# A change to a kernel

A Trainium2 kernel in raw Bass. Each change is traced through the code before it is run; then its result is given, and at the end why.

## The inputs

From the reference program:

~~~python
kernel_name = 'mk_lm_tower_d1_tok_ids512_r4_daef56'
~~~

The reference program's inputs, by name, type and shape:

~~~text
x: int32 [16, 256]
fside_BS_position: float32 [16, 256]
L0_tok_embeddings: float32 [3072, 128]
L0_tok_centers: float32 [3072]
L0_tok_log_variances: float32 [3072]
L0_attn_W_DQ: float32 [128, 64]
L0_attn_W_UQ: float32 [64, 256]
L0_attn_W_QR: float32 [64, 256]
L0_attn_W_DKV: float32 [128, 128]
L0_attn_W_UK: float32 [128, 64]
L0_attn_W_UV: float32 [128, 128]
L0_attn_W_KR: float32 [128, 64]
L0_attn_W_VR: float32 [128, 512]
L0_attn_W_O: float32 [512, 128]
L0_attn_q_ln_w: float32 [64]
L0_attn_kv_ln_w: float32 [128]
L0_attn_q_head_norm_w: float32 [64]
L0_attn_k_head_norm_w: float32 [64]
L0_ffn_w1: float32 [64, 128, 256]
L0_ffn_b1: float32 [64, 256]
L0_ffn_w2: float32 [64, 256, 128]
L0_ffn_b2: float32 [64, 128]
L0_ffn_router_w: float32 [128, 64]
L0_ffn_router_b: float32 [64]
~~~

## The kernel

This version passes the check below. Parts that the changes do not touch are left out, as marked.

~~~python
from contextlib import ExitStack
import numpy as np
import concourse.bass as bass
from concourse import mybir
F32 = mybir.dt.float32
F32R = mybir.dt.float32r
I32 = mybir.dt.int32
ACT = mybir.ActivationFunctionType
ALU = mybir.AluOpType
AX = mybir.AxisListType
P = 128
BATCH, SEQ, DIM = 16, 256, 128
TOKENS = BATCH * SEQ
TILES = TOKENS // P
CENTERS = 3072
CHUNKS = CENTERS // P
TOPK = 10
CHR_JUMP = 2.0
HEADS, KV, HD, DN, DR = 8, 2, 64, 32, 32
GROUP = HEADS // KV
LQ, LKV = 64, 128
EXPERTS, HIDDEN, ACTIVE = 64, 256, 42
DROPPED = EXPERTS - ACTIVE
RMS_EPS = 1e-6
LN_EPS = 1e-5
MARK = -3.0e38
MASKED = -1.0e30
GT = 512
GROUPS = 4
SWEEP_TOKENS = GROUPS * GT
SWEEPS = TOKENS // SWEEP_TOKENS
# ... lines 32 to 38 stand in the diff
NH = HEADS + KV
def after(eng, sem, value):
    if not isinstance(value, int) or value > 0:
        eng.wait_ge(sem, value)
def hold(eng, sem, value):
    eng.wait_ge(sem, value)
    if not isinstance(value, int):
        eng.nop(nofuse=True)
def chain(eng, sem, done):
    count = [done]
    def mark(instruction):
        instruction.then_inc(sem, 1)
        count[0] = count[0] + 1
    def settle():
        hold(eng, sem, count[0])
    def link(instruction):
        mark(instruction)
        settle()
    return mark, settle, link
def chained(eng, sem, done):
    return chain(eng, sem, done)[2]
def repeat(eng, step, n, body=2):
    for t in range(body):
        step(t, t)
    with eng.Fori(1, n // body) as i:
        for b in range(body):
            step(i * body + b, b)
def in_range(t, n):
    return not isinstance(t, int) or 0 <= t < n
# ... lines 68 to 73 stand in the diff
        h = keep("h", [P, TILES, DIM])
        ident = keep("ident", [P, P])
        ones_row = keep("ones_row", [1, P])
        mv = keep("mv", [P, TILES, 2])
        rstd = keep("rstd", [P, TILES])
        with ExitStack() as attention:
            def part(name, shape, dt=F32):
                return attention.enter_context(nc.sbuf_tensor(name, shape, dt))
            w = {
                "latent": part("w_latent", [P, C_COLS]),
# ... lines 84 to 93 left out
                "cos": part("cos2", [P, SEQ // P, DR]),
                "sin": part("sin2", [P, SEQ // P, DR]),
            }
            causal = part("causal", [P, P])
            w_loaded = attention.enter_context(nc.semaphore("w_loaded"))
            with ExitStack() as tower:
                flag = tower.enter_context(nc.sbuf_tensor("flag", [1, 1], I32))
                e = embed_buffers(nc, tower)
                npos = tower.enter_context(nc.sbuf_tensor("npos", [P, TILES], F32))
# ... lines 103 to 111 stand in the diff
                ss = mid.enter_context(nc.sbuf_tensor("ss", [P, TILES, 2], F32))
                hs = mid.enter_context(nc.sbuf_tensor("hs", [P, TILES, NH], F32))
                with ExitStack() as first:
                    c_raw = first.enter_context(nc.sbuf_tensor("c_raw", [P, TILES, C_COLS], F32))
                    project(nc, h, ident, w, w_loaded, mv, rstd, c_raw, ss)
                    heads(nc, ident, w["q"], w["kv"], w["cos"], w["sin"], c_raw, ss, qk, v_all, hs)
                attend(nc, h, ident, causal, w["out"], w["k_scale"], qk, v_all, hs, mv)
        with ExitStack() as last:
            x_hi = last.enter_context(nc.sbuf_tensor("x_hi", [P, TOKENS], F32R))
# ... lines 121 to 126 left out
def load_attention(sp, w, loaded, w_dq, w_uq, w_qr, w_dkv, w_uk, w_uv, w_kr, w_vr, w_o, q_ln, kv_ln, q_hn, k_hn,
                   rope_cos, rope_sin):
    def load(to, source):
        sp.dma_start(to, source).then_inc(loaded, 16)
# ... lines 131 to 151 left out
    for c in range(2):
        at = slice(c * half, (c + 1) * half)
        load(w["cos"][:, :, at], rope_cos.rearrange("(t p) d -> p t d", p=P))
        load(w["sin"][:, :, at], rope_sin[c].rearrange("(t p) d -> p t d", p=P))
    assert len(issued) == LOADS_OF_ATTENTION
def embed_buffers(nc, ctx):
    def sb(name, shape):
        return ctx.enter_context(nc.sbuf_tensor(name, shape, F32))
    return {
# ... lines 161 to 246 stand in the diff
        z_ready = sem("z_ready")
        gauss_ready = sem("gauss_ready")
        sel_step = sem("sel_step")
        fin_step = sem("fin_step")
        chosen = sem("chosen")
        turned = sem("turned")
# ... lines 253 to 271 stand in the diff
                if in_range(t, TILES):
                    after(act, chosen, t - (RING - 1))
                    act.activation(z[:, r, :], cent[:], ACT.Square, bias=npos[:, bass.ds(t, 1)]).then_inc(squared, 1)
            def exponential(t, r):
                if in_range(t, TILES):
                    act.wait_ge(z_ready, t + 1)
                    act.activation(gauss[:, r, :], z[:, r, :], ACT.Exp).then_inc(gauss_ready, 1)
            def copy_out(t, k):
                if in_range(t, TILES):
                    act.wait_ge(turned, t * PARTS + (k + 1))
                    after(act, product, (t - 1) * PARTS + (k + 1))
                    act.activation(gauss_t[:, k], ps_t[k][:], ACT.Copy).then_inc(copied, 1)
# ... lines 284 to 297 stand in the diff
            engine_program(act, body)
        @block.gpsimd
        def _(pool):
            def step(t, r):
# ... lines 302 to 364 stand in the diff
                link(dve.match_replace(z[:, r, :], top_a[:], z[:, r, :], MARK))
                link(dve.max(top_b[:], z[:, r, :]))
                link(dve.memset(top_b[:, TOPK - 8:8], MARK))
                link(dve.match_replace(z[:, r, :], top_b[:], z[:, r, :], MARK))
                dve.scalar_tensor_tensor(out=gauss[:, r, :], in0=z[:, r, :], scalar=MARK, in1=gauss[:, r, :],
# ... lines 370 to 378 stand in the diff
                    link(dve.reciprocal(rsum[:, ro:ro + 1], wsum[:, ro:ro + 1]))
                    dve.wait_ge(product, (done + 1) * PARTS)
                    link(dve.tensor_scalar(h[:, done, :], ps_h[:, ro % 2, 0:DIM], rsum[:, ro:ro + 1], None, ALU.mult))
# ... lines 382 to 403 stand in the diff
            def turn(t, r, k):
                if in_range(t, TILES):
                    pe.wait_ge(chosen, t + 1)
                    after(pe, copied, (t - 1) * PARTS + (k + 1))
                    for c in range(PC):
                        at = (k * PC + c) * P
                        last = pe.transpose(ps_t[k][:, c, :], gauss[:, r, at:at + P], ident[:])
                    last.then_inc(turned, 1)
            def multiply(t, b, k):
                if in_range(t, TILES):
                    if k == 0:
                        after(pe, tile_done, t - 1)
                    pe.wait_ge(copied, t * PARTS + (k + 1))
                    for c in range(PC):
                        last = pe.matmul(ps_h[:, b, 0:DIM], gauss_t[:, k, c, :], table[:, k * PC + c, :],
                                         start=(k == 0 and c == 0), stop=(k == PARTS - 1 and c == PC - 1))
                    last.then_inc(product, 1)
            def step(t, r):
                for k in range(PARTS):
# ... lines 423 to 437 stand in the diff
        def sb(name, shape, dt=F32):
            return ctx.enter_context(nc.sbuf_tensor(name, shape, dt))
        def sem(name):
            return ctx.enter_context(nc.semaphore(name))
        vr_t = sb("vr_t", [P, GROUP, DIM])
        ps_vr = ctx.enter_context(nc.psum_tensor("ps_vr", [P, GROUP, P], F32))
        ps_m = ctx.enter_context(nc.psum_tensor("ps_m", [P, 512], F32))
        vr_turned = sem("vr_turned")
# ... lines 446 to 460 left out
        turned = sem("p_turned")
# ... lines 462 to 464 left out
        squared = sem("p_squared")
        block = ctx.enter_context(nc.Block(name="project"))
        @block.scalar
        def _(act):
            act.wait_ge(var_eps, 1)
            act.activation(root[:], shifted[:], ACT.Sqrt).then_inc(rooted, 1)
            def copy_latents(t, b):
                if in_range(t, TILES):
                    act.wait_ge(projected, t + 1)
                    act.activation(c_raw[:, t, :], ps_c[:, b, 0:C_COLS], ACT.Copy).then_inc(c_copied, 1)
            def step(t, b):
                act.wait_ge(turned, t + 1)
                act.activation(x_t[:, b, :], ps_x[:, b, 0:P], ACT.Copy).then_inc(x_copied, 1)
                copy_latents(t - 1, 1 - b)
# ... lines 479 to 481 left out
        def _(dve):
            dve.tensor_scalar(shifted[:], mv[:, :, 1], LN_EPS, None, ALU.add).then_inc(var_eps, 1)
# ... lines 484 to 491 left out
            dve.tensor_copy(w["latent"][:, C_RES:C_COLS], ps_m[:, 0:DIM]).then_inc(w_ready, 1)
            dve.wait_ge(rooted, 1)
            dve.reciprocal(rstd[:], root[:]).then_inc(rstd_ready, 1)
            dve.wait_ge(rstd_ready, 1)
            def finish(t):
                if in_range(t, TILES):
                    hold(dve, c_copied, t + 1)
                    for k, at in enumerate((slice(C_Q, C_KV), slice(C_KV, C_KR))):
                        dve.scalar_tensor_tensor(out=junk[:, at], in0=c_raw[:, t, at], scalar=1.0,
                                                 in1=c_raw[:, t, at], op0=ALU.mult, op1=ALU.mult,
                                                 accum_out=ss[:, t, k:k + 1])
                    dve.tensor_tensor(h[:, t, :], h[:, t, :], c_raw[:, t, C_RES:C_COLS], ALU.add
                                      ).then_inc(squared, 1)
            def norm(t, r):
                if in_range(t, TILES):
                    after(dve, turned, t - (XN - 1))
                    dve.tensor_scalar(xn[:, r, :], h[:, t, :], mv[:, t, 0:1], rstd[:, bass.ds(t, 1)], ALU.subtract,
                                      ALU.mult).then_inc(normed, 1)
            def step(t, r):
                norm(t, r)
                after(dve, squared, t - 3)
                finish(t - 3)
# ... lines 514 to 517 left out
        def _(pe):
# ... lines 519 to 528 left out
            def product(t, b):
# ... lines 530 to 533 left out
            def step(t, r):
                b = r % 2
                pe.wait_ge(normed, t + 1)
                after(pe, x_copied, t - 1)
                pe.transpose(ps_x[:, b, 0:P], xn[:, r, :], ident[:]).then_inc(turned, 1)
                if not isinstance(t, int) or t >= 1:
                    product(t - 1, 1 - b)
            repeat(pe, step, TILES, XN)
            product(TILES - 1, 1)
def heads(nc, ident, w_q, w_kv, cos2, sin2, c_raw, ss, qk, v_all, hs):
    with ExitStack() as ctx:
        def sb(name, shape, dt=F32):
            return ctx.enter_context(nc.sbuf_tensor(name, shape, dt))
        def sem(name):
            return ctx.enter_context(nc.semaphore(name))
# ... lines 549 to 563 left out
        turned = sem("c_turned")
# ... lines 565 to 569 left out
        squares = sem("squares")
        head_sums = sem("head_sums")
        block = ctx.enter_context(nc.Block(name="heads"))
        half = DR // 2
        @block.scalar
        def _(act):
# ... lines 576 to 593 left out
            def step(t, r):
                b = r % 2
                if in_range(t, TILES):
                    act.wait_ge(turned, t + 1)
                    act.activation(c_t[0:LQ, b, 0:P], ps_ct[0:LQ, b, 0:P], ACT.Copy)
                    act.activation(c_t[:, b, P:2 * P], ps_ct[:, b, P:2 * P], ACT.Copy).then_inc(c_copied, 1)
                norm(t + 2, b)
                copy_out(t - 1, 1 - b)
# ... lines 602 to 608 left out
        def _(dve):
# ... lines 610 to 639 left out
        def _(pool):
            def step(t, b):
                pool.wait_ge(roped, t + 1)
                after(pool, head_sums, t - 1)
                pool.tensor_tensor(sq[:, b], qk[:, t], qk[:, t], ALU.mult).then_inc(squares, 1)
            repeat(pool, step, TILES)
        @block.tensor
        def _(pe):
            def product(t, b):
# ... lines 649 to 654 left out
            def step(t, b):
                pe.wait_ge(normed, t + 1)
                if not isinstance(t, int) or t >= 2:
                    hold(pe, c_copied, t - 1)
                pe.transpose(ps_ct[0:LQ, b, 0:P], cn[:, b, 0:LQ], ident[:])
                pe.transpose(ps_ct[:, b, P:2 * P], cn[:, b, LQ:], ident[:]).then_inc(turned, 1)
                if not isinstance(t, int) or t >= 1:
                    product(t - 1, 1 - b)
            repeat(pe, step, TILES)
            product(TILES - 1, 1)
def attend(nc, h, ident, causal, w_out, k_scale, qk, v_all, hs, mv):
    UNITS = 2 * BATCH
    with ExitStack() as ctx:
        def sb(name, shape, dt=F32):
            return ctx.enter_context(nc.sbuf_tensor(name, shape, dt))
        def sem(name):
            return ctx.enter_context(nc.semaphore(name))
# ... lines 672 to 684 left out
        stats = sb("a_stats", [P, 6])
        mvt = sb("a_mvt", [P, 2])
# ... lines 687 to 708 left out
        mixed = sem("mixed")
# ... lines 710 to 713 left out
        block = ctx.enter_context(nc.Block(name="attend"))
        def blocks_before(u, r):
            whole = u // 2 if isinstance(u, int) else (u - r % 2) // 2
# ... lines 717 to 722 left out
        def _(act):
# ... lines 724 to 743 left out
            def exps(u, r):
                if in_range(u, UNITS):
                    keys = (r % 2 + 1) * P
                    act.wait_ge(max_ready, u + 1)
                    for n in range(HEADS):
                        last = act.activation(sm[:, r, n, 0:keys], sm[:, r, n, 0:keys], ACT.Exp,
                                              bias=neg_max[:, r, n:n + 1], accum_out=rowsum[:, r, n:n + 1])
# ... lines 751 to 763 left out
        def _(pool):
# ... lines 765 to 776 left out
            def step(u, r):
                norm_qk(u, r)
                copy_v(u - 2, (r - 2) % 4)
# ... lines 780 to 783 left out
        def _(dve):
# ... lines 785 to 820 left out
            def statistics(u):
                if in_range(u, UNITS):
                    link = chained(dve, mv_step, u * 3)
# ... lines 824 to 842 left out
        def _(pe):
# ... lines 844 to 874 left out
            def mix(u, r, turning):
# ... lines 876 to 929 left out
    QUADS = TILES // QT
    with ExitStack() as ctx:
        def sb(name, shape, dt=F32):
            return ctx.enter_context(nc.sbuf_tensor(name, shape, dt))
        def sem(name):
            return ctx.enter_context(nc.semaphore(name))
# ... lines 936 to 949 left out
        left = sb("left", [P, QT, EXPERTS])
        low = sb("low", [P, QT, 8])
# ... lines 952 to 963 left out
        turned = sem("r_turned")
# ... lines 965 to 978 left out
        block = ctx.enter_context(nc.Block(name="route"))
# ... lines 980 to 1013 left out
            def step(q, b):
                copy_x(q, b)
                act.wait_ge(d1_ready, q + 1)
                act.activation(e1[:], d1[:], ACT.Exp).then_inc(exp_one, 1)
                copy_comb(q - 1, 1 - b)
                act.wait_ge(d2_ready, q + 1)
                act.activation(e2[:], d2[:], ACT.Exp, scale=-1.0).then_inc(exp_two, 1)
# ... lines 1021 to 1023 left out
        def _(pool):
            def step(q, b):
                pool.wait_ge(hi_ready, q + 1)
                pool.tensor_tensor(x_lo[:, cols(q)], x_s[:, b], x_hi[:, cols(q)].bitcast(F32), ALU.subtract
                                   ).then_inc(x_used, 1)
            repeat(pool, step, QUADS)
            for r in range(SPLIT_EARLY):
                split_weights(pool, f, r, r, 32)
# ... lines 1032 to 1085 left out
            def step(q, b):
                if not isinstance(q, int) or q > 0:
                    hold(dve, comb_ready, q)
                probabilities(q, b)
                choose(q, b)
# ... lines 1091 to 1120 left out
            def step(q, r):
                turn_x(q, r % 2)
                logit(q, r % 2)
                turn_comb(q - 1, (r - 1) % 2)
# ... lines 1125 to 1127 left out
    def sb(name, shape, dt=F32):
        return ctx.enter_context(nc.sbuf_tensor(name, shape, dt))
    def sem(name):
        return ctx.enter_context(nc.semaphore(name))
# ... lines 1132 to 1158 left out
        row = self.comb_rows[bass.ds(EXPERTS - 1 - e, 1), bass.ds(w * SWEEP_TOKENS, SWEEP_TOKENS)]
# ... lines 1160 to 1170 left out
    RING = LAG
# ... lines 1172 to 1177 left out
        def sb(name, shape, dt=F32):
            return ctx.enter_context(nc.sbuf_tensor(name, shape, dt))
        def sem(name):
            return ctx.enter_context(nc.semaphore(name))
# ... lines 1182 to 1189 left out
        ps_h = ctx.enter_context(nc.psum_tensor("f_ps_h", [P, 2, HC, GT], F32))
# ... lines 1191 to 1201 left out
        stored = sem("stored")
        block = ctx.enter_context(nc.Block(name="experts"))
# ... lines 1204 to 1396 left out
~~~

## The check

Each version is built for the chip and then run in the instruction-level simulator with its race detector on. The run must end, and the outputs must be finite and agree with the reference within bounds. A version can fail by a data race, a semaphore race, a deadlock, NaN or inf, wrong values, a read of memory that it has not written, or a refusal by the build. The simulator fills memory that was never written with NaN and refuses most reads of bytes that still belong to an earlier tile. The race detector takes semaphore waits and drains, with what follows from them, as order. Queue order serves between TensorE's matmuls and transposes, except in the row-tile case below; on another engine it does not order a compute instruction's write after an earlier compute instruction's read, whatever the distance. It also counts as data races, when nothing orders them, two engines on one PSUM bank and 32-partition quadrant, reads included; two matmuls from different row tiles of one tiling mode into one bank and quadrant; and two Pool instructions in which different Q7 cores both read or both write the same 16 partitions, the cores being counted from each operand's start partition. A wait on an engine's compute instruction covers its earlier compute instructions. Most reads of SBUF or PSUM bytes last written under another tensor's name are refused, padding included.

## Change 1, to the kernel above

~~~diff
--- before.py
+++ after.py
@@ -32,7 +32,12 @@
 WRING = 4
 SPLIT_EARLY = 2
 PARTS = 2
-CLASSES = 4
+BLOCKS = 24
+SLOTS = 256
+SLOT_TILES = BLOCKS * SLOTS // P
+SPILL = BLOCKS * SLOTS
+ROWS = SPILL + TOKENS
+QUAD = 4
 LOADS_OF_ATTENTION = 7 + 6 * KV + 4
 C_Q, C_KV, C_KR, C_COLS = 0, LQ, LQ + LKV, LQ + LKV + KV * DR + DIM
 C_RES = C_COLS - DIM
@@ -68,6 +73,8 @@
 def lm_tower(nc, tok, pos, emb, centers, logvar, w_dq, w_uq, w_qr, w_dkv, w_uk, w_uv, w_kr, w_vr, w_o,
              q_ln, kv_ln, q_hn, k_hn, w1, b1, w2, b2_rev, router_rev, router_b_rev, rope_cos, rope_sin, out):
     comb_rows = nc.dram_tensor("comb_rows", [EXPERTS, TOKENS], F32, kind="Internal").ap()
+    by_slot = nc.dram_tensor("by_slot", [ROWS, P], F32, kind="Internal").ap()
+    mixed_rows = nc.dram_tensor("mixed_rows", [ROWS, DIM], F32, kind="Internal").ap()
     with ExitStack() as whole:
         def keep(name, shape, dt=F32):
             return whole.enter_context(nc.sbuf_tensor(name, shape, dt))
@@ -103,9 +110,9 @@
                 def load_weights(sp):
                     return load_attention(sp, w, w_loaded, w_dq, w_uq, w_qr, w_dkv, w_uk, w_uv, w_kr, w_vr, w_o,
                                           q_ln, kv_ln, q_hn, k_hn, rope_cos, rope_sin)
-                setup(nc, tok, pos, centers, logvar, emb, e, ident, ones_row, causal, npos)
-                embed(nc, e, h, ident, npos, mv, flag, False, load_weights)
-                embed(nc, e, h, ident, npos, mv, flag, True, None)
+                embed_by_block(nc, tok, pos, centers, logvar, emb, e, h, ident, ones_row, causal, npos, mv, flag,
+                               by_slot, mixed_rows, load_weights)
+                embed_general(nc, e, h, ident, npos, mv, flag)
             with ExitStack() as mid:
                 qk = mid.enter_context(nc.sbuf_tensor("qk", [P, TILES, NH, HD], F32))
                 v_all = mid.enter_context(nc.sbuf_tensor("v_all", [P, TILES, KV * HD], F32))
@@ -161,86 +168,371 @@
         "cent": sb("cent", [P, CENTERS]),
         "neg_prec": sb("neg_prec", [P, CENTERS]),
         "table": sb("table", [P, CHUNKS, DIM]),
-        "z": sb("z", [P, 4, CENTERS]),
-        "gauss": sb("gauss", [P, 4, CENTERS]),
-        "gauss_t": sb("gauss_t", [P, PARTS, CHUNKS // PARTS, P]),
-        "cent_in": ctx.enter_context(nc.semaphore("cent_in")),
-        "logvar_in": ctx.enter_context(nc.semaphore("logvar_in")),
-        "table_in": ctx.enter_context(nc.semaphore("table_in")),
     }
-def setup(nc, tok, pos, centers, logvar, emb, e, ident, ones_row, causal, npos):
+def embed_by_block(nc, tok, pos, centers, logvar, emb, e, h, ident, ones_row, causal, npos, mv, flag, by_slot,
+                   mixed_rows, load_weights):
+    QUADS = TILES // QUAD
+    LOADS = SLOT_TILES // QUAD
+    HRING = 3
+    table = e["table"]
     with ExitStack() as ctx:
         def sb(name, shape, dt=F32):
-            return ctx.enter_context(nc.sbuf_tensor(name, shape, dt))
+            return ctx.enter_context(nc.sbuf_tensor("b_" + name, shape, dt))
         def sem(name):
-            return ctx.enter_context(nc.semaphore(name))
+            return ctx.enter_context(nc.semaphore("b_" + name))
         tok_rows = sb("tok_rows", [TILES, P], I32)
         pos_rows = sb("pos_rows", [TILES, P])
         tok_f = sb("tok_f", [TILES, P])
         abs_rows = sb("abs_rows", [TILES, P])
-        ps_pos = ctx.enter_context(nc.psum_tensor("ps_pos", [P, 512], F32))
+        tok_all = sb("tok_all", [BLOCKS, TOKENS], I32)
+        is_block = sb("is_block", [BLOCKS, TOKENS])
+        blocks = sb("blocks", [BLOCKS, 2, P])
+        block_exp = sb("block_exp", [BLOCKS, P])
+        edges = sb("edges", [BLOCKS, 3])
+        edge_diag = sb("edge_diag", [BLOCKS, 3, BLOCKS])
+        zeros = sb("zeros", [P, P])
+        ones = sb("ones", [P, P])
+        earlier = sb("earlier", [P, P])
+        block_id = sb("block_id", [P, BLOCKS])
+        block_col = sb("block_col", [BLOCKS, 1])
+        spill = sb("spill", [P, TILES])
+        goes_on = sb("goes_on", [P, BLOCKS, TILES])
+        tokpos = sb("tokpos", [P, 2, TILES])
+        own = sb("own", [P, BLOCKS, TILES])
+        counts = sb("counts", [P, BLOCKS])
+        rank = sb("rank", [P, BLOCKS, TILES])
+        place = sb("place", [P, TILES])
+        known = sb("known", [P, TILES])
+        held = sb("held", [P, TILES])
+        slot = sb("slot", [P, TILES])
+        dest = sb("dest", [P, TILES], I32)
+        square = sb("square", [P, 2, QUAD, P])
+        z = sb("z", [P, 2, QUAD, P])
+        left = sb("left", [P, QUAD, P])
+        top_a = sb("top_a", [P, QUAD, 8])
+        top_b = sb("top_b", [P, TILES, 8])
+        gauss = sb("gauss", [P, TILES, P])
+        wsum = sb("wsum", [P, TILES])
+        rsum = sb("rsum", [P, TILES])
+        far = sb("far", [P, BLOCKS, TILES])
+        beyond = sb("beyond", [P, BLOCKS, TILES])
+        nearest = sb("nearest", [P, TILES])
+        doubt = sb("doubt", [P, TILES])
+        doubts = sb("doubts", [P, 1])
+        gauss_s = sb("gauss_s", [P, SLOT_TILES, P])
+        gauss_t = sb("gauss_t", [P, 2, QUAD * P])
+        mixed = sb("mixed", [P, HRING, QUAD, DIM])
+        stats = sb("stats", [P, QUAD, 6])
+        ps_g = ctx.enter_context(nc.psum_tensor("b_ps_g", [P, 4, 512], F32))
+        ps_a = ctx.enter_context(nc.psum_tensor("b_ps_a", [P, 512], F32))
+        ps_b = ctx.enter_context(nc.psum_tensor("b_ps_b", [P, 512], F32))
         rows_in = sem("rows_in")
-        zeroed = sem("zeroed")
+        tok_in = sem("tok_in")
+        blocks_in = sem("blocks_in")
+        table_in = sem("table_in")
+        wide_in = sem("wide_in")
+        cleared = sem("cleared")
+        consts = sem("consts")
         masks = sem("masks")
-        posf = sem("posf")
+        found_block = sem("found_block")
+        block_expd = sem("block_expd")
+        blocks_ready = sem("blocks_ready")
+        edges_ready = sem("edges_ready")
+        edges_spread = sem("edges_spread")
         abs_ready = sem("abs_ready")
-        pos_t = sem("pos_t")
-        block = ctx.enter_context(nc.Block(name="setup"))
+        pos_turned = sem("pos_turned")
+        npos_ready = sem("npos_ready")
+        counted = sem("counted")
+        based = sem("based")
+        dest_ready = sem("dest_ready")
+        step_done = sem("step_done")
+        gathered = sem("gathered")
+        squared = sem("squared")
+        z_ready = sem("z_ready")
+        gauss_ready = sem("gauss_ready")
+        chosen = sem("chosen")
+        scattered = sem("scattered")
+        slots_in = [sem(f"slots_in{k}") for k in range(LOADS)]
+        turned = sem("turned")
+        copied = sem("copied")
+        mixed_ready = sem("mixed_ready")
+        mixed_copied = sem("mixed_copied")
+        stored = sem("stored")
+        rows_back = [sem(f"rows_back{q}") for q in range(QUADS)]
+        doubts_ready = sem("doubts_ready")
+        flag_summed = sem("flag_summed")
+        block = ctx.enter_context(nc.Block(name="by_block"))
+        edges_at = slice(BLOCKS, BLOCKS + 3 * BLOCKS)
+        def of_tile(q, k):
+            return ps_g[:, 2 * (q % 2) + k // 2, (k % 2) * 2 * P:(k % 2 + 1) * 2 * P]
         @block.sync
         def _(sp):
             sp.dma_start(tok_rows[:], tok.rearrange("b (t p) -> (b t) p", p=P)).then_inc(rows_in, 16)
             sp.dma_start(pos_rows[:], pos.rearrange("b (t p) -> (b t) p", p=P)).then_inc(rows_in, 16)
-            for to, row, there in ((e["cent"], centers, e["cent_in"]), (e["neg_prec"], logvar, e["logvar_in"])):
-                sp.dma_start(to[:], row.rearrange("(a n) -> a n", a=1).broadcast_to([P, CENTERS])).then_inc(there, 16)
-            sp.dma_start(e["table"][:], emb.rearrange("(c p) d -> p c d", p=P)).then_inc(e["table_in"], 16)
+            sp.dma_start(tok_all[:], tok.rearrange("(a b) s -> a (b s)", a=1).broadcast_to([BLOCKS, TOKENS])
+                         ).then_inc(tok_in, 16)
+            sp.dma_start(blocks[:, 0, :], centers.rearrange("(b j) -> b j", j=P)).then_inc(blocks_in, 16)
+            sp.dma_start(blocks[:, 1, :], logvar.rearrange("(b j) -> b j", j=P)).then_inc(blocks_in, 16)
+            sp.wait_ge(consts, 3)
+            sp.dma_start(by_slot[0:SPILL, :].rearrange("(s p) d -> p s d", p=P),
+                         zeros[:].unsqueeze(1).broadcast_to([P, SLOT_TILES, P])).then_inc(cleared, 16)
+            sp.dma_start(table[:], emb.rearrange("(c p) d -> p c d", p=P)).then_inc(table_in, 16)
+            load_weights(sp)
+            for to, row in ((e["cent"], centers), (e["neg_prec"], logvar)):
+                sp.dma_start(to[:], row.rearrange("(a n) -> a n", a=1).broadcast_to([P, CENTERS])
+                             ).then_inc(wide_in, 16)
+            sp.wait_ge(scattered, 16 * TILES)
+            for i in range(LOADS):
+                at = slice(i * QUAD * P, (i + 1) * QUAD * P)
+                sp.dma_start(gauss_s[:, i * QUAD:(i + 1) * QUAD, :],
+                             by_slot[at, :].rearrange("(s p) d -> p s d", p=P)).then_inc(slots_in[i], 16)
+            for i in range(LOADS):
+                at = slice(i * QUAD * P, (i + 1) * QUAD * P)
+                sp.wait_ge(mixed_copied, i + 1)
+                sp.dma_start(mixed_rows[at, :].rearrange("(s p) d -> p s d", p=P), mixed[:, i % HRING]
+                             ).then_inc(stored, 16)
+            sp.wait_ge(wide_in, 32)
         @block.gpsimd
         def _(pool):
-            pool.memset(ident[:], 0.0).then_inc(zeroed, 1)
-            pool.memset(causal[:], 0.0).then_inc(zeroed, 1)
-            pool.memset(ones_row[:], 1.0).then_inc(zeroed, 1)
-            pool.wait_ge(zeroed, 3)
+            pool.memset(ident[:], 0.0).then_inc(consts, 1)
+            pool.memset(ones[:], 1.0).then_inc(consts, 1)
+            pool.memset(zeros[:], 0.0).then_inc(consts, 1)
+            pool.iota(block_col[:], pattern=[[0, 1]], base=0, channel_multiplier=1,
+                      allow_small_or_imprecise_dtypes=True).then_inc(consts, 1)
+            pool.iota(block_id[:], pattern=[[1, BLOCKS]], base=0, channel_multiplier=0,
+                      allow_small_or_imprecise_dtypes=True).then_inc(consts, 1)
+            pool.iota(spill[:], pattern=[[P, TILES]], base=SPILL, channel_multiplier=1,
+                      allow_small_or_imprecise_dtypes=True).then_inc(consts, 1)
+            pool.wait_ge(consts, 6)
             pool.affine_select(out=ident[:], in_=ident[:], compare_op=ALU.not_equal, fill=1.0, base=0,
                                pattern=[[-1, P]], channel_multiplier=1).then_inc(masks, 1)
-            pool.affine_select(out=causal[:], in_=causal[:], compare_op=ALU.is_ge, fill=MASKED, base=0,
+            pool.affine_select(out=earlier[:], in_=ones[:], compare_op=ALU.is_gt, fill=0.0, base=0,
+                               pattern=[[1, P]], channel_multiplier=-1).then_inc(masks, 1)
+            pool.affine_select(out=goes_on[:], in_=ones[:, 0:1].unsqueeze(2).broadcast_to([P, BLOCKS, TILES]),
+                               compare_op=ALU.is_gt, fill=0.0, base=0, pattern=[[0, BLOCKS], [1, TILES]],
+                               channel_multiplier=0).then_inc(masks, 1)
+            pool.wait_ge(tok_in, 16)
+            pool.tensor_scalar(is_block[:], tok_all[:], block_col[:, 0:1], None, ALU.is_equal
+                               ).then_inc(found_block, 1)
+            pool.memset(ones_row[:], 1.0).then_inc(consts, 1)
+            pool.affine_select(out=causal[:], in_=zeros[:], compare_op=ALU.is_ge, fill=MASKED, base=0,
                                pattern=[[-1, P]], channel_multiplier=1).then_inc(masks, 1)
+            pool.wait_ge(cleared, 16)
+            pool.wait_ge(dest_ready, 1)
+            for t in range(TILES):
+                pool.wait_ge(chosen, t + 1)
+                pool.indirect_dma_start(by_slot, bass.IndirectOffsetOnAxis(ap=dest[:, t:t + 1], axis=0),
+                                        gauss[:, t, :], None).then_inc(scattered, 16)
+            pool.wait_ge(stored, 16 * LOADS)
+            for t in range(TILES):
+                pool.indirect_dma_start(h[:, t, :], None, mixed_rows,
+                                        bass.IndirectOffsetOnAxis(ap=dest[:, t:t + 1], axis=0)
+                                        ).then_inc(rows_back[t // QUAD], 16)
+        @block.scalar
+        def _(act):
+            act.wait_ge(blocks_in, 32)
+            act.activation(block_exp[:], blocks[:, 1, :], ACT.Exp, scale=-1.0).then_inc(block_expd, 1)
+            def squares(q):
+                act.wait_ge(gathered, q + 1)
+                if q >= 2:
+                    act.wait_ge(z_ready, q - 1)
+                for k in range(QUAD):
+                    t = q * QUAD + k
+                    last = act.activation(square[:, q % 2, k, :], of_tile(q, k)[:, 0:P], ACT.Square,
+                                          bias=npos[:, t:t + 1])
+                last.then_inc(squared, 1)
+            def exponentials(q):
+                act.wait_ge(z_ready, q + 1)
+                act.activation(gauss[:, q * QUAD:(q + 1) * QUAD, :], z[:, q % 2], ACT.Exp).then_inc(gauss_ready, 1)
+            act.wait_ge(npos_ready, 1)
+            squares(0)
+            for q in range(QUADS):
+                if q + 1 < QUADS:
+                    squares(q + 1)
+                exponentials(q)
+            for i in range(LOADS):
+                act.wait_ge(turned, i + 1)
+                if i >= 2:
+                    act.wait_ge(mixed_ready, i - 1)
+                act.activation(gauss_t[:, i % 2], ps_g[:, i % 2, :], ACT.Copy).then_inc(copied, 1)
         @block.vector
         def _(dve):
+            mark, settle, link = chain(dve, step_done, 0)
+            def over_blocks(of_tiles):
+                return of_tiles.unsqueeze(1).broadcast_to([P, BLOCKS, TILES])
+            def over_tiles(of_blocks):
+                return of_blocks.unsqueeze(2).broadcast_to([P, BLOCKS, TILES])
             dve.wait_ge(rows_in, 32)
-            dve.tensor_copy(tok_f[:], tok_rows[:]).then_inc(posf, 1)
-            dve.wait_ge(posf, 1)
+            link(dve.tensor_copy(tok_f[:], tok_rows[:]))
             dve.scalar_tensor_tensor(out=abs_rows[:], in0=tok_f[:], scalar=CHR_JUMP, in1=pos_rows[:],
                                      op0=ALU.mult, op1=ALU.add).then_inc(abs_ready, 1)
-            dve.wait_ge(pos_t, 1)
-            dve.tensor_scalar(npos[:], ps_pos[:, 0:TILES], -1.0, None, ALU.mult)
+            dve.wait_ge(blocks_in, 32)
+            dve.tensor_reduce(edges[:, 0:1], blocks[:, 0, :], AX.X, ALU.min)
+            mark(dve.tensor_reduce(edges[:, 1:2], blocks[:, 0, :], AX.X, ALU.max))
+            dve.wait_ge(pos_turned, 1)
+            mark(dve.tensor_copy(tokpos[:].rearrange("p a t -> p (a t)"), ps_a[:, 0:2 * TILES]))
+            dve.tensor_scalar(npos[:], ps_a[:, TILES:2 * TILES], -1.0, None, ALU.mult).then_inc(npos_ready, 1)
+            dve.wait_ge(block_expd, 1)
+            dve.tensor_scalar(blocks[:, 1, :], block_exp[:], -0.5, -1.0e38, ALU.mult, ALU.max
+                              ).then_inc(blocks_ready, 1)
+            settle()
+            dve.wait_ge(consts, 6)
+            link(dve.tensor_tensor(own[:], over_blocks(tokpos[:, 0, :]), over_tiles(block_id[:]), ALU.is_equal))
+            dve.tensor_reduce(counts[:], own[:], AX.X, ALU.add).then_inc(counted, 1)
+            dve.wait_ge(masks, 3)
+            link(dve.tensor_tensor_scan(rank[:].rearrange("p b t -> p (b t)"),
+                                        goes_on[:].rearrange("p b t -> p (b t)"),
+                                        own[:].rearrange("p b t -> p (b t)"), 0.0, ALU.mult, ALU.add))
+            dve.wait_ge(based, 1)
+            link(dve.tensor_tensor(rank[:], rank[:], over_tiles(ps_b[:, 0:BLOCKS]), ALU.add))
+            link(dve.tensor_tensor(rank[:], rank[:], own[:], ALU.mult))
+            link(dve.tensor_reduce(place[:], rank[:].rearrange("p b t -> p t b"), AX.X, ALU.add))
+            dve.tensor_scalar(known[:], place[:], 1.0, None, ALU.is_ge)
+            link(dve.scalar_tensor_tensor(out=slot[:], in0=tokpos[:, 0, :], scalar=float(SLOTS), in1=place[:],
+                                          op0=ALU.mult, op1=ALU.add))
+            dve.scalar_tensor_tensor(out=held[:], in0=place[:], scalar=float(SLOTS), in1=known[:], op0=ALU.is_le,
+                                     op1=ALU.mult)
+            link(dve.scalar_tensor_tensor(out=slot[:], in0=slot[:], scalar=-1.0, in1=spill[:], op0=ALU.add,
+                                          op1=ALU.subtract))
+            link(dve.tensor_tensor(slot[:], slot[:], held[:], ALU.mult))
+            dve.tensor_tensor(dest[:], slot[:], spill[:], ALU.add).then_inc(dest_ready, 1)
+            for q in range(QUADS):
+                b, tiles = q % 2, range(QUAD)
+                dve.wait_ge(squared, q + 1)
+                if q >= 2:
+                    dve.wait_ge(gauss_ready, q - 1)
+                for k in (0, 2):
+                    prec = ps_g[:, 2 * b + k // 2, :].rearrange("p (k a j) -> p k a j", k=2, a=2)[:, :, 1, :]
+                    last = dve.tensor_tensor(z[:, b, k:k + 2, :], square[:, b, k:k + 2, :], prec, ALU.mult)
+                last.then_inc(z_ready, 1)
+                hold(dve, z_ready, q + 1)
+                for k in tiles:
+                    last = dve.max(top_a[:, k, :], z[:, b, k, :])
+                link(last)
+                for k in tiles:
+                    last = dve.match_replace(left[:, k, :], top_a[:, k, :], z[:, b, k, :], MARK)
+                link(last)
+                for k in tiles:
+                    last = dve.max(top_b[:, q * QUAD + k, :], left[:, k, :])
+                link(last)
+                dve.wait_ge(gauss_ready, q + 1)
+                for k in tiles:
+                    t = q * QUAD + k
+                    dve.scalar_tensor_tensor(out=gauss[:, t, :], in0=z[:, b, k, :],
+                                             scalar=top_b[:, t, TOPK - 9:TOPK - 8], in1=gauss[:, t, :],
+                                             op0=ALU.is_ge, op1=ALU.mult, accum_out=wsum[:, t:t + 1]
+                                             ).then_inc(chosen, 1)
+            dve.wait_ge(blocks_ready, 1)
+            link(dve.tensor_reduce(edges[:, 2:3], blocks[:, 1, :], AX.X, ALU.max))
+            link(dve.tensor_scalar(edges[:, 2:3], edges[:, 2:3], 0.9999, None, ALU.mult))
+            dve.wait_ge(masks, 1)
+            dve.tensor_tensor(edge_diag[:], ident[0:BLOCKS, 0:BLOCKS].unsqueeze(1).broadcast_to([BLOCKS, 3, BLOCKS]),
+                              edges[:].unsqueeze(2).broadcast_to([BLOCKS, 3, BLOCKS]), ALU.mult
+                              ).then_inc(edges_ready, 1)
+            dve.wait_ge(edges_spread, 1)
+            low, high, weakest = (over_tiles(ps_b[:, edges_at][:, k * BLOCKS:(k + 1) * BLOCKS]) for k in range(3))
+            position = over_blocks(tokpos[:, 1, :])
+            dve.tensor_tensor(far[:], low, position, ALU.subtract)
+            link(dve.tensor_tensor(beyond[:], position, high, ALU.subtract))
+            link(dve.tensor_tensor(far[:], far[:], beyond[:], ALU.max))
+            link(dve.scalar_tensor_tensor(out=far[:], in0=far[:], scalar=0.0, in1=far[:], op0=ALU.max, op1=ALU.mult))
+            link(dve.tensor_tensor(far[:], far[:], weakest, ALU.mult))
+            link(dve.scalar_tensor_tensor(out=far[:], in0=own[:], scalar=MASKED, in1=far[:], op0=ALU.mult, op1=ALU.add))
+            link(dve.tensor_reduce(nearest[:], far[:].rearrange("p b t -> p t b"), AX.X, ALU.max))
+            link(dve.tensor_tensor(nearest[:], nearest[:], top_b[:, :, TOPK - 8], ALU.max))
+            link(dve.tensor_tensor(doubt[:], nearest[:], top_b[:, :, TOPK - 9], ALU.is_ge))
+            link(dve.scalar_tensor_tensor(out=doubt[:], in0=held[:], scalar=1.0, in1=doubt[:], op0=ALU.is_lt,
+                                          op1=ALU.max))
+            dve.tensor_reduce(doubts[:], doubt[:], AX.X, ALU.max).then_inc(doubts_ready, 1)
+            dve.wait_ge(chosen, TILES)
+            link(dve.reciprocal(rsum[:], wsum[:]))
+            for i in range(LOADS):
+                dve.wait_ge(mixed_ready, i + 1)
+                if i >= HRING:
+                    dve.wait_ge(stored, 16 * (i - HRING + 1))
+                dve.tensor_copy(mixed[:, i % HRING].rearrange("p s d -> p (s d)"), ps_g[:, 2 + i % 2, :]
+                                ).then_inc(mixed_copied, 1)
+            for q in range(QUADS):
+                at = slice(q * QUAD, (q + 1) * QUAD)
+                dve.wait_ge(rows_back[q], 16 * QUAD)
+                link(dve.tensor_tensor(h[:, at, :], h[:, at, :],
+                                       rsum[:, at].unsqueeze(2).broadcast_to([P, QUAD, DIM]), ALU.mult))
+                for k in range(QUAD):
+                    last = dve.bn_stats(stats[:, k, :], h[:, q * QUAD + k, :])
+                link(last)
+                for k in range(QUAD):
+                    last = dve.bn_aggr(mv[:, q * QUAD + k, :], stats[:, k, :])
+                link(last)
+            dve.wait_ge(flag_summed, 1)
+            dve.tensor_copy(flag[:], ps_a[0:1, 2 * TILES:2 * TILES + 1])
         @block.tensor
         def _(pe):
-            pe.wait_ge(masks, 2)
+            pe.wait_ge(masks, 3)
             pe.wait_ge(abs_ready, 1)
-            pe.transpose(ps_pos[:, 0:TILES], abs_rows[:], ident[0:TILES, 0:TILES]).then_inc(pos_t, 1)
-def embed(nc, e, h, ident, npos, mv, flag, general, load_weights):
+            pe.transpose(ps_a[:, 0:TILES], tok_f[:], ident[0:TILES, 0:TILES])
+            pe.transpose(ps_a[:, TILES:2 * TILES], abs_rows[:], ident[0:TILES, 0:TILES]).then_inc(pos_turned, 1)
+            def gather(q):
+                if q >= 2:
+                    pe.wait_ge(z_ready, q - 1)
+                for k in range(QUAD):
+                    t = q * QUAD + k
+                    last = pe.matmul(of_tile(q, k), is_block[:, t * P:(t + 1) * P],
+                                     blocks[:].rearrange("b a j -> b (a j)"), start=True, stop=True)
+                last.then_inc(gathered, 1)
+            pe.wait_ge(blocks_ready, 1)
+            pe.wait_ge(found_block, 1)
+            gather(0)
+            pe.wait_ge(counted, 1)
+            pe.matmul(ps_b[:, 0:BLOCKS], earlier[:], counts[:], start=True, stop=True).then_inc(based, 1)
+            for q in range(1, QUADS):
+                gather(q)
+            pe.wait_ge(edges_ready, 1)
+            pe.matmul(ps_b[:, edges_at], ones[0:BLOCKS, :], edge_diag[:].rearrange("b a c -> b (a c)"), start=True,
+                      stop=True).then_inc(edges_spread, 1)
+            pe.wait_ge(doubts_ready, 1)
+            pe.matmul(ps_a[0:1, 2 * TILES:2 * TILES + 1], doubts[:], ones[:, 0:1], start=True, stop=True
+                      ).then_inc(flag_summed, 1)
+            def turn(i):
+                pe.wait_ge(slots_in[i], 16)
+                if i >= 2:
+                    pe.wait_ge(copied, i - 1)
+                for s in range(QUAD):
+                    last = pe.transpose(ps_g[:, i % 2, s * P:(s + 1) * P], gauss_s[:, i * QUAD + s, :], ident[:])
+                last.then_inc(turned, 1)
+            def mix(i):
+                pe.wait_ge(copied, i + 1)
+                if i >= 2:
+                    pe.wait_ge(mixed_copied, i - 1)
+                for s in range(QUAD):
+                    last = pe.matmul(ps_g[:, 2 + i % 2, s * DIM:(s + 1) * DIM], gauss_t[:, i % 2, s * P:(s + 1) * P],
+                                     table[:, (i * QUAD + s) * P // SLOTS, :], start=True, stop=True)
+                last.then_inc(mixed_ready, 1)
+            pe.wait_ge(table_in, 16)
+            turn(0)
+            for i in range(LOADS):
+                if i + 1 < LOADS:
+                    turn(i + 1)
+                mix(i)
+def embed_general(nc, e, h, ident, npos, mv, flag):
     RING = 4
     PC = CHUNKS // PARTS
-    kind = "g_" if general else "e_"
-    cent, neg_prec, table, z, gauss, gauss_t = (e[k] for k in ("cent", "neg_prec", "table", "z", "gauss", "gauss_t"))
+    cent, neg_prec, table = (e[k] for k in ("cent", "neg_prec", "table"))
     with ExitStack() as ctx:
         def sb(name, shape, dt=F32):
-            return ctx.enter_context(nc.sbuf_tensor(kind + name, shape, dt))
+            return ctx.enter_context(nc.sbuf_tensor("g_" + name, shape, dt))
         def sem(name):
-            return ctx.enter_context(nc.semaphore(kind + name))
-        found = sb("found", [P, CLASSES, 8])
-        left = sb("left", [P, CLASSES, 8])
-        eighth = sb("eighth", [P, 1])
-        doubt = sb("doubt", [P, TILES])
-        doubts = sb("doubts", [P, 1])
-        ones_col = sb("ones_col", [P, 1])
+            return ctx.enter_context(nc.semaphore("g_" + name))
+        z = sb("z", [P, RING, CENTERS])
+        gauss = sb("gauss", [P, RING, CENTERS])
+        gauss_t = sb("gauss_t", [P, PARTS, CHUNKS // PARTS, P])
         top_a = sb("top_a", [P, 8])
         top_b = sb("top_b", [P, 8])
         wsum = sb("wsum", [P, RING])
         rsum = sb("rsum", [P, RING])
         stats = sb("stats", [P, 6])
         mvt = sb("mvt", [P, 2])
-        ps_t = [ctx.enter_context(nc.psum_tensor(f"{kind}ps_t{k}", [P, PC, P], F32)) for k in range(PARTS)]
-        ps_h = ctx.enter_context(nc.psum_tensor(kind + "ps_h", [P, 2, 512], F32))
+        ps_t = [ctx.enter_context(nc.psum_tensor(f"g_ps_t{k}", [P, PC, P], F32)) for k in range(PARTS)]
+        ps_h = ctx.enter_context(nc.psum_tensor("g_ps_h", [P, 2, 512], F32))
         prec_exp = sem("prec_exp")
         prec = sem("prec")
         squared = sem("squared")
@@ -253,19 +545,10 @@
         copied = sem("copied")
         product = sem("product")
         tile_done = sem("tile_done")
-        flag_step = sem("flag_step")
-        flag_summed = sem("flag_summed")
-        block = ctx.enter_context(nc.Block(name=kind + "embed"))
+        block = ctx.enter_context(nc.Block(name="g_embed"))
         def engine_program(eng, body):
-            if not general:
-                body(eng)
-                return
             with eng.If(eng.value_load(flag[0:1, 0:1], min_val=0, max_val=P) > 0):
                 body(eng)
-        if load_weights is not None:
-            @block.sync
-            def _(sp):
-                load_weights(sp)
         @block.scalar
         def _(act):
             def square(t, r):
@@ -284,14 +567,10 @@
             def step(t, r):
                 copy_out(t - 3, 0)
                 square(t, r)
-                if isinstance(t, int) and t == 0 and not general:
-                    act.wait_ge(e["logvar_in"], 16)
-                    act.activation(neg_prec[:], neg_prec[:], ACT.Exp, scale=-1.0).then_inc(prec_exp, 1)
                 copy_out(t - 3, 1)
                 exponential(t - 1, (r - 1) % RING)
             def body(act):
-                if not general:
-                    act.wait_ge(e["cent_in"], 16)
+                act.activation(neg_prec[:], neg_prec[:], ACT.Exp, scale=-1.0).then_inc(prec_exp, 1)
                 repeat(act, step, TILES, RING)
                 for t in range(TILES, TILES + 3):
                     step(t, t % RING)
@@ -302,63 +581,12 @@
                 pool.wait_ge(squared, t + 1)
                 pool.tensor_tensor(z[:, r, :], z[:, r, :], neg_prec[:], ALU.mult).then_inc(z_ready, 1)
             def body(pool):
-                if not general:
-                    pool.wait_ge(prec, 1)
+                pool.wait_ge(prec, 1)
                 repeat(pool, step, TILES, RING)
             engine_program(pool, body)
         @block.vector
         def _(dve):
-            def quick_step(t, r):
-                now, old = in_range(t, TILES), in_range(t - 3, TILES)
-                mark, settle, _ = chain(dve, sel_step, t * 5)
-                done, ro = t - 3, (r - 3) % RING
-                mark_old, settle_old, _ = chain(dve, fin_step, done * 4)
-                if now:
-                    hold(dve, z_ready, t + 1)
-                    if not isinstance(t, int) or t > 0:
-                        hold(dve, chosen, t)
-                    of_class = z[:, r, :].rearrange("p (n c) -> p c n", c=CLASSES)
-                    for c in range(CLASSES):
-                        last = dve.max(found[:, c, :], of_class[:, c, :])
-                    mark(last)
-                if old:
-                    dve.wait_ge(chosen, done + 1)
-                    mark_old(dve.reciprocal(rsum[:, ro:ro + 1], wsum[:, ro:ro + 1]))
-                if now:
-                    settle()
-                    dve.tensor_reduce(eighth[:], found[:, :, 7], AX.X, ALU.max)
-                    mark(dve.max(top_a[:], found[:]))
-                if old:
-                    settle_old()
-                    dve.wait_ge(product, (done + 1) * PARTS)
-                    mark_old(dve.tensor_scalar(h[:, done, :], ps_h[:, ro % 2, 0:DIM], rsum[:, ro:ro + 1], None,
-                                               ALU.mult))
-                if now:
-                    settle()
-                    mark(dve.match_replace(left[:], top_a[:], found[:], MARK))
-                if old:
-                    settle_old()
-                    mark_old(dve.bn_stats(stats[:], h[:, done, :]))
-                if now:
-                    settle()
-                    mark(dve.max(top_b[:], left[:]))
-                if old:
-                    settle_old()
-                    mark_old(dve.bn_aggr(mvt[:], stats[:]))
-                if now:
-                    settle()
-                    mark(dve.tensor_scalar(doubt[:, bass.ds(t, 1)], eighth[:], top_b[:, TOPK - 8:TOPK - 7],
-                                           top_b[:, TOPK - 9:TOPK - 8], ALU.max, ALU.is_ge))
-                if old:
-                    settle_old()
-                    dve.tensor_copy(mv[:, done, :], mvt[:]).then_inc(tile_done, 1)
-                if now:
-                    settle()
-                    dve.wait_ge(gauss_ready, t + 1)
-                    dve.scalar_tensor_tensor(out=gauss[:, r, :], in0=z[:, r, :], scalar=top_b[:, TOPK - 9:TOPK - 8],
-                                             in1=gauss[:, r, :], op0=ALU.is_ge, op1=ALU.mult,
-                                             accum_out=wsum[:, r:r + 1]).then_inc(chosen, 1)
-            def general_select(t, r):
+            def select(t, r):
                 link = chained(dve, sel_step, t * 5)
                 hold(dve, gauss_ready, t + 1)
                 link(dve.max(top_a[:], z[:, r, :]))
@@ -370,9 +598,9 @@
                                          op0=ALU.is_le, op1=ALU.mult, accum_out=wsum[:, r:r + 1]
                                          ).then_inc(chosen, 1)
                 hold(dve, chosen, t + 1)
-            def general_step(t, r):
+            def step(t, r):
                 if in_range(t, TILES):
-                    general_select(t, r)
+                    select(t, r)
                 done, ro = t - 3, (r - 3) % RING
                 if in_range(done, TILES):
                     link = chained(dve, fin_step, done * 4)
@@ -382,22 +610,14 @@
                     link(dve.bn_stats(stats[:], h[:, done, :]))
                     link(dve.bn_aggr(mvt[:], stats[:]))
                     dve.tensor_copy(mv[:, done, :], mvt[:]).then_inc(tile_done, 1)
-            def step(t, r):
-                (general_step if general else quick_step)(t, r)
                 if not isinstance(t, int) or t >= 3:
                     hold(dve, tile_done, t - 2)
             def body(dve):
-                if not general:
-                    dve.memset(ones_col[:], 1.0).then_inc(flag_step, 1)
-                    dve.wait_ge(prec_exp, 1)
-                    dve.tensor_scalar(neg_prec[:], neg_prec[:], -0.5, None, ALU.mult).then_inc(prec, 1)
+                dve.wait_ge(prec_exp, 1)
+                dve.tensor_scalar(neg_prec[:], neg_prec[:], -0.5, None, ALU.mult).then_inc(prec, 1)
                 repeat(dve, step, TILES, RING)
                 for t in range(TILES, TILES + 3):
                     step(t, t % RING)
-                if not general:
-                    dve.tensor_reduce(doubts[:], doubt[:], AX.X, ALU.max).then_inc(flag_step, 1)
-                    dve.wait_ge(flag_summed, 1)
-                    dve.tensor_copy(flag[:], ps_h[0:1, 0, 0:1])
             engine_program(dve, body)
         @block.tensor
         def _(pe):
@@ -423,15 +643,8 @@
                     turn(t, r, k)
                     multiply(t - 1, (r - 1) % 2, k)
             def body(pe):
-                if not general:
-                    pe.wait_ge(e["table_in"], 16)
                 repeat(pe, step, TILES, RING)
                 step(TILES, 0)
-                if not general:
-                    pe.wait_ge(flag_step, 2)
-                    pe.wait_ge(tile_done, TILES)
-                    pe.matmul(ps_h[0:1, 0, 0:1], doubts[:], ones_col[:], start=True, stop=True
-                              ).then_inc(flag_summed, 1)
             engine_program(pe, body)
 def project(nc, h, ident, w, w_loaded, mv, rstd, c_raw, ss):
     with ExitStack() as ctx:
~~~

### Trace

1. The hunks, in order.
   - Constants: CLASSES goes. BLOCKS 24, SLOTS 256, SLOT_TILES 48, SPILL 6144, ROWS 10240 and QUAD 4 come in.
   - Two Internal DRAM tensors, `by_slot` and `mixed_rows`, of 10240 rows.
   - Calls: `setup` and two `embed` calls become `embed_by_block` and `embed_general`.
   - `embed_buffers` keeps cent, neg_prec and table, and loses z, gauss, gauss_t and three semaphores.
   - `embed_by_block`: six PSUM banks (ps_g 4, ps_a, ps_b), about 118 KB of SBUF, arrays `slots_in[12]` and `rows_back[8]`, single `scattered` and `stored`, and programs on all five engines.
   - `embed_general`: own z, gauss and gauss_t. `prec_exp` and `prec` move inside the If, and the quick branches go.

2. Space. tok_all and is_block take 32768 bytes, gauss 16384, gauss_s 24576, square, z and gauss_t 12288, mixed 6144, and own, rank, goes_on, far and beyond 15360. The small buffers bring it to about 117970. The old z, gauss and gauss_t were 110592. With h (16384), the three wide buffers (36864) and some 10 KB of weights, the total is near 182 KB, below the roughly 208 KiB usable. PSUM is 6 banks here and 3+3+2 = 8 in the general block, whose scope opens later. Space closes.

3. Ranks. `goes_on` is 0 at t = 0 and 1 after it, so the scan restarts in each block and counts inclusively. `earlier[k, m]` is 1 where m - k > 0, so the matmul with `counts` adds owners in lower partitions. Then slot = 256*tok + place - 1, between 0 and 6143 for a held token. Tokens not held go to 6144 + token. Are those rows of `mixed_rows` written? The stores cover 48*128 = 6144 rows only, so a spilled token would gather unwritten DRAM. With 24 blocks the mean load is 4096/24 = 171 against 256. The input drawing is left out, so this stays a possibility only.

4. First DVE phase. tok_f is linked before use. `mark(tensor_copy(tokpos))` and the edge reductions are covered by `settle()`. `known` is unlinked, but the linked `slot` after it covers it before `held` reads it. `held` is covered by the next link. Act reads raw `blocks[:, 1]` before DVE overwrites it, by `dve.wait_ge(block_expd, 1)`. These close.

5. Quads on ps_g. `of_tile(q, k)` is bank 2*(q%2) + k//2. Quad 0 uses banks 0 and 1, quad 1 uses 2 and 3. `gather(2)` waits z_ready 1, so the product of quad 0 has read banks 0 and 1, after `squared`. DVE on quad q and Act on q+1 are on different banks. `square` at q = 2 is rewritten after z_ready 1. z slot 0 at q = 2 waits gauss_ready 1 for Act, and the links of quad 1 cover DVE's own reads of quad 0. Quad 7 is the same with z_ready 6. These close.

6. ps_a and ps_b. The flag matmul writes ps_a after `doubts_ready`, past both DVE reads. The edge matmul follows `edges_ready`, past the read of `ps_b[:, 0:BLOCKS]`. `turn(0)` on bank 0 comes after `doubts_ready`, hence after all quads. Each DVE instruction has at most one PSUM tensor input (`low`, `high`, `weakest` are each paired with SBUF). These close.

7. Pool. `consts` reaches 6 before the ident, ones and zeros reads. SP's `wait_ge(consts, 3)` needs the first three of one engine's increments, which come in that engine's order. All Pool operands start at partition 0, so each core keeps its 16 partitions. GpSimd touches no PSUM. Indirect DMAs are issued from GpSimd, as the Trainium skill's DMA page asks.

8. DMA semaphores. rows_in 32, blocks_in 32, wide_in 32, scattered 16*32 = 512, rows_back[q] 64 and Pool's stored 16*12 = 192 are all full totals, so no subset can meet them. Each `slots_in[i]` has one DMA. The clear is waited by `pool.wait_ge(cleared, 16)` before any scatter.

9. The mixed pipeline. `turn(i)` waits copied i-1, Act rewrites `gauss_t[:, i % 2]` after mixed_ready i-1, and `mix(i)` waits mixed_copied i-1. At i = 2 these mean units of index 0 are done, and i = 11 gives index 9. No cycle is seen.

10. The ring `mixed` has three slots. DVE has `if i >= HRING: dve.wait_ge(stored, 16 * (i - HRING + 1))`, and SP has `sp.wait_ge(mixed_copied, i + 1)` followed by the store with `.then_inc(stored, 16)`. Does anything keep one store in flight? DVE copies units 0, 1 and 2 with no wait on `stored`. SP issues stores 0, 1 and 2 as `mixed_copied` reaches 1, 2, 3, and never waits on `stored`. So three DMAs are outstanding on one semaphore.

11. At i = 3 DVE waits stored >= 16 and then writes slot 0, which store 0 reads. Those 16 may come from store 0, or from store 1 or 2, or be a mix of engine completions. The Trainium skill's DMA page says completion is not FIFO per issuing engine, and that a wait for 16·(k+1) can pass before DMA k has landed when two in flight share a semaphore. At i = 4 the wait is 32, with stores 1, 2 and 3 possibly open, and so on to i = 11 with 144. Could another wait order them? Before these copies DVE waits only on mixed_ready, which comes from PE, and PE waits on mixed_copied, not on stores. Nothing closes it. This is a wait that different increments can meet, and behind it lies an unordered overwrite of `mixed[:, 0]`.

12. Remaining places. Pool gathers h after stored 192, and DVE rescales after rows_back[q] reaches 64. stats is rewritten after the linked bn_aggr. In `embed_general`, neg_prec is exponentiated in place, DVE waits prec_exp, and Pool waits prec. cent and neg_prec have landed by `sp.wait_ge(wide_in, 32)`. ones_row and causal are written by Pool before the block ends. The scatters go to distinct rows, since each dest is unique. These close.

13. Weighing. The spilled-row read depends on inputs not shown. The shared `stored` with intermediate thresholds stands on every run, from i = 3 on, and is reported through the semaphore before any overwritten bytes matter. The forecast is a semaphore race on `stored`. The remaining doubt is whether the detector takes equal stores from one queue as ordered.

Verdict before the run: it fails with a semaphore race (chance of passing: 32 in 100).

### Result

The version failed with a semaphore race.

~~~text
SemaphoreRace: DVE (I-745) waits for semaphore $143 b_stored >= 16, which can be met by SP (I-98) (incremented it to 16) and also by SP (I-102) (incremented it to 48): on hardware the wait may pass after either.
~~~

## Trying a fix

Steps 10 and 11 found this fault: DVE (I-745) is the wait of i = 3 for `b_stored >= 16`, meant for store 0, SP (I-98); SP (I-102) is store 2, whose increment reaches 48. One semaphore per slot of `mixed` separates them.

~~~diff
--- before.py
+++ after.py
@@ -258,5 +258,5 @@
         mixed_ready = sem("mixed_ready")
         mixed_copied = sem("mixed_copied")
-        stored = sem("stored")
+        stored = [sem(f"stored{k}") for k in range(HRING)]
         rows_back = [sem(f"rows_back{q}") for q in range(QUADS)]
         doubts_ready = sem("doubts_ready")
@@ -291,5 +291,5 @@
                 sp.wait_ge(mixed_copied, i + 1)
                 sp.dma_start(mixed_rows[at, :].rearrange("(s p) d -> p s d", p=P), mixed[:, i % HRING]
-                             ).then_inc(stored, 16)
+                             ).then_inc(stored[i % HRING], 16)
             sp.wait_ge(wide_in, 32)
         @block.gpsimd
@@ -324,5 +324,6 @@
                 pool.indirect_dma_start(by_slot, bass.IndirectOffsetOnAxis(ap=dest[:, t:t + 1], axis=0),
                                         gauss[:, t, :], None).then_inc(scattered, 16)
-            pool.wait_ge(stored, 16 * LOADS)
+            for k in range(HRING):
+                pool.wait_ge(stored[k], 16 * (LOADS // HRING))
             for t in range(TILES):
                 pool.indirect_dma_start(h[:, t, :], None, mixed_rows,
@@ -450,5 +451,5 @@
                 dve.wait_ge(mixed_ready, i + 1)
                 if i >= HRING:
-                    dve.wait_ge(stored, 16 * (i - HRING + 1))
+                    dve.wait_ge(stored[i % HRING], 16 * (i // HRING))
                 dve.tensor_copy(mixed[:, i % HRING].rearrange("p s d -> p (s d)"), ps_g[:, 2 + i % 2, :]
                                 ).then_inc(mixed_copied, 1)
~~~

Store i + 3 is issued only after DVE has waited for store i and copied unit i + 3, so each slot's semaphore has one store in flight. LOADS is 12 and HRING 3, so Pool waits for the full 64 on each, 192 in all. Two more semaphores are the only new cost. The main doubt is a second fault behind this one, such as unwritten rows of `mixed_rows` gathered for spilled tokens. Chance of passing: 85 in 100.

The patched version stopped with an error in the simulator.

~~~text
RuntimeError: Attempt to wait on semaphore #153 f_y_added but uncleared and last updated by b_rows_back7
~~~

### A second try, on top of the first

The `b_stored` race no longer shows; another fault does. `b_stored` was $143, so with two more semaphores `b_rows_back7` is $153, `b_doubts_ready` 154 and `b_flag_summed` 155. The stack frees them last first, so a pool that hands out freed numbers only once fresh ones run out, likely here, gives 155, 154, then 153, to `f_y_added`, uncleared. The change raised the tower's semaphores from 37 (3 + 6 + 2 * 14) to 65 (53 + 12); the first patch made 67. A repair has to return to 37. `slots_in` and `rows_back` become one each with full totals, `stored` one with SP waiting for each store. Seven one-time DVE signals share a counter, as do four of PE, and `found_block` joins `masks`. That leaves 25 + 12 = 37.

~~~diff
--- before.py
+++ after.py
@@ -235,15 +235,8 @@
         consts = sem("consts")
         masks = sem("masks")
-        found_block = sem("found_block")
+        found_block = masks
         block_expd = sem("block_expd")
-        blocks_ready = sem("blocks_ready")
-        edges_ready = sem("edges_ready")
-        edges_spread = sem("edges_spread")
-        abs_ready = sem("abs_ready")
-        pos_turned = sem("pos_turned")
-        npos_ready = sem("npos_ready")
-        counted = sem("counted")
-        based = sem("based")
-        dest_ready = sem("dest_ready")
+        abs_ready = npos_ready = blocks_ready = counted = dest_ready = edges_ready = doubts_ready = sem("dve_stage")
+        pos_turned = based = edges_spread = flag_summed = sem("pe_stage")
         step_done = sem("step_done")
         gathered = sem("gathered")
@@ -253,13 +246,11 @@
         chosen = sem("chosen")
         scattered = sem("scattered")
-        slots_in = [sem(f"slots_in{k}") for k in range(LOADS)]
+        slots_in = sem("slots_in")
         turned = sem("turned")
         copied = sem("copied")
         mixed_ready = sem("mixed_ready")
         mixed_copied = sem("mixed_copied")
-        stored = [sem(f"stored{k}") for k in range(HRING)]
-        rows_back = [sem(f"rows_back{q}") for q in range(QUADS)]
-        doubts_ready = sem("doubts_ready")
-        flag_summed = sem("flag_summed")
+        stored = sem("stored")
+        rows_back = sem("rows_back")
         block = ctx.enter_context(nc.Block(name="by_block"))
         edges_at = slice(BLOCKS, BLOCKS + 3 * BLOCKS)
@@ -286,10 +277,12 @@
                 at = slice(i * QUAD * P, (i + 1) * QUAD * P)
                 sp.dma_start(gauss_s[:, i * QUAD:(i + 1) * QUAD, :],
-                             by_slot[at, :].rearrange("(s p) d -> p s d", p=P)).then_inc(slots_in[i], 16)
+                             by_slot[at, :].rearrange("(s p) d -> p s d", p=P)).then_inc(slots_in, 16)
             for i in range(LOADS):
                 at = slice(i * QUAD * P, (i + 1) * QUAD * P)
                 sp.wait_ge(mixed_copied, i + 1)
+                if i > 0:
+                    sp.wait_ge(stored, 16 * i)
                 sp.dma_start(mixed_rows[at, :].rearrange("(s p) d -> p s d", p=P), mixed[:, i % HRING]
-                             ).then_inc(stored[i % HRING], 16)
+                             ).then_inc(stored, 16)
             sp.wait_ge(wide_in, 32)
         @block.gpsimd
@@ -319,15 +312,14 @@
                                pattern=[[-1, P]], channel_multiplier=1).then_inc(masks, 1)
             pool.wait_ge(cleared, 16)
-            pool.wait_ge(dest_ready, 1)
+            pool.wait_ge(dest_ready, 5)
             for t in range(TILES):
                 pool.wait_ge(chosen, t + 1)
                 pool.indirect_dma_start(by_slot, bass.IndirectOffsetOnAxis(ap=dest[:, t:t + 1], axis=0),
                                         gauss[:, t, :], None).then_inc(scattered, 16)
-            for k in range(HRING):
-                pool.wait_ge(stored[k], 16 * (LOADS // HRING))
+            pool.wait_ge(stored, 16 * LOADS)
             for t in range(TILES):
                 pool.indirect_dma_start(h[:, t, :], None, mixed_rows,
                                         bass.IndirectOffsetOnAxis(ap=dest[:, t:t + 1], axis=0)
-                                        ).then_inc(rows_back[t // QUAD], 16)
+                                        ).then_inc(rows_back, 16)
         @block.scalar
         def _(act):
@@ -346,5 +338,5 @@
                 act.wait_ge(z_ready, q + 1)
                 act.activation(gauss[:, q * QUAD:(q + 1) * QUAD, :], z[:, q % 2], ACT.Exp).then_inc(gauss_ready, 1)
-            act.wait_ge(npos_ready, 1)
+            act.wait_ge(npos_ready, 2)
             squares(0)
             for q in range(QUADS):
@@ -385,5 +377,5 @@
                                         goes_on[:].rearrange("p b t -> p (b t)"),
                                         own[:].rearrange("p b t -> p (b t)"), 0.0, ALU.mult, ALU.add))
-            dve.wait_ge(based, 1)
+            dve.wait_ge(based, 2)
             link(dve.tensor_tensor(rank[:], rank[:], over_tiles(ps_b[:, 0:BLOCKS]), ALU.add))
             link(dve.tensor_tensor(rank[:], rank[:], own[:], ALU.mult))
@@ -424,5 +416,5 @@
                                              op0=ALU.is_ge, op1=ALU.mult, accum_out=wsum[:, t:t + 1]
                                              ).then_inc(chosen, 1)
-            dve.wait_ge(blocks_ready, 1)
+            dve.wait_ge(blocks_ready, 3)
             link(dve.tensor_reduce(edges[:, 2:3], blocks[:, 1, :], AX.X, ALU.max))
             link(dve.tensor_scalar(edges[:, 2:3], edges[:, 2:3], 0.9999, None, ALU.mult))
@@ -431,5 +423,5 @@
                               edges[:].unsqueeze(2).broadcast_to([BLOCKS, 3, BLOCKS]), ALU.mult
                               ).then_inc(edges_ready, 1)
-            dve.wait_ge(edges_spread, 1)
+            dve.wait_ge(edges_spread, 3)
             low, high, weakest = (over_tiles(ps_b[:, edges_at][:, k * BLOCKS:(k + 1) * BLOCKS]) for k in range(3))
             position = over_blocks(tokpos[:, 1, :])
@@ -451,10 +443,10 @@
                 dve.wait_ge(mixed_ready, i + 1)
                 if i >= HRING:
-                    dve.wait_ge(stored[i % HRING], 16 * (i // HRING))
+                    dve.wait_ge(stored, 16 * (i - HRING + 1))
                 dve.tensor_copy(mixed[:, i % HRING].rearrange("p s d -> p (s d)"), ps_g[:, 2 + i % 2, :]
                                 ).then_inc(mixed_copied, 1)
             for q in range(QUADS):
                 at = slice(q * QUAD, (q + 1) * QUAD)
-                dve.wait_ge(rows_back[q], 16 * QUAD)
+                dve.wait_ge(rows_back, 16 * TILES)
                 link(dve.tensor_tensor(h[:, at, :], h[:, at, :],
                                        rsum[:, at].unsqueeze(2).broadcast_to([P, QUAD, DIM]), ALU.mult))
@@ -465,5 +457,5 @@
                     last = dve.bn_aggr(mv[:, q * QUAD + k, :], stats[:, k, :])
                 link(last)
-            dve.wait_ge(flag_summed, 1)
+            dve.wait_ge(flag_summed, 4)
             dve.tensor_copy(flag[:], ps_a[0:1, 2 * TILES:2 * TILES + 1])
         @block.tensor
@@ -481,19 +473,19 @@
                                      blocks[:].rearrange("b a j -> b (a j)"), start=True, stop=True)
                 last.then_inc(gathered, 1)
-            pe.wait_ge(blocks_ready, 1)
-            pe.wait_ge(found_block, 1)
+            pe.wait_ge(blocks_ready, 3)
+            pe.wait_ge(found_block, 4)
             gather(0)
-            pe.wait_ge(counted, 1)
+            pe.wait_ge(counted, 4)
             pe.matmul(ps_b[:, 0:BLOCKS], earlier[:], counts[:], start=True, stop=True).then_inc(based, 1)
             for q in range(1, QUADS):
                 gather(q)
-            pe.wait_ge(edges_ready, 1)
+            pe.wait_ge(edges_ready, 6)
             pe.matmul(ps_b[:, edges_at], ones[0:BLOCKS, :], edge_diag[:].rearrange("b a c -> b (a c)"), start=True,
                       stop=True).then_inc(edges_spread, 1)
-            pe.wait_ge(doubts_ready, 1)
+            pe.wait_ge(doubts_ready, 7)
             pe.matmul(ps_a[0:1, 2 * TILES:2 * TILES + 1], doubts[:], ones[:, 0:1], start=True, stop=True
                       ).then_inc(flag_summed, 1)
             def turn(i):
-                pe.wait_ge(slots_in[i], 16)
+                pe.wait_ge(slots_in, 16 * LOADS)
                 if i >= 2:
                     pe.wait_ge(copied, i - 1)
~~~

The tower again takes 37 semaphores, as in the passing version, so later blocks should get the numbers they had. Each shared counter has one engine behind it, with waits in program order: DVE 1 to 7, PE 1 to 4, Pool's masks 4. The DMA counters are full totals, or one store at a time. The risks are a miscounted stage, and that the reading of how numbers are handed out is an inference from one message. Chance of passing: 85 in 100.

The patched version passed the check.

The pass bears out both cures together: SP now has one store in flight, and no uncleared semaphore is reported. It was not run on a chip. More order than needed is added: stores run singly, `turn(0)` waits for all twelve slot loads, and DVE for all 32 row gathers. "A repair has to return to 37" is unproven: 37 sufficed. Reuse of freed numbers rested on left-out allocation code. The first forecast's "only new cost" missed the semaphore clash.

## Why change 1 failed

The Trainium skill's DMA page gives the rule: one semaphore per in-flight slot. Waiting for each store before issuing the next serves too, since every later increment is then ordered after those counted. Before the change the tower had no ring drained by stores, so nothing needed this order.

The second run showed another rule: a semaphore last updated under an earlier name must be cleared before it is waited on under a new one. The message gives that rule. The second try's reading of how numbers are handed out fits the message and the pass, but the allocation code is not printed. On that reading, the tower's smaller count protected the kernel before the change. The last patch clears no semaphore; it avoids the clash by taking fewer.

A chip would be exposed to the first fault: the copy at i = 3 could overwrite slot 0 while store 0 still reads it, sending wrong rows to `mixed_rows` (not run).

The trace in hindsight. Steps 10 and 11 decided it, and the recount agrees: 16 at i = 3, 32 at i = 4, 144 at i = 11. Step 13's doubt, whether stores from one queue count as ordered, is settled for this wait on their shared semaphore: they do not. The trace counted SBUF and PSUM but not semaphores, where the second fault lay; step 1's arrays `slots_in[12]` and `rows_back[8]` were the hint. The weights' 10 KB in step 2 rest on left-out lines. The mean load of 171 in step 3 assumes all ids below 24, which nothing printed shows. Gathers from rows of `mixed_rows` that no store writes stay open: the patched version still gathers through `dest` and passed, which clears them for the inputs of this check at most.

To carry over. When a ring of SBUF slots is drained by DMAs, check whether a wait for part of the total on their shared semaphore guards slot reuse while later DMAs may be in flight. A wait for the full total, such as Pool's 192 here, is not exposed to this. Where a change or its repair adds semaphores, count them as well, over the blocks that follow too.
